# Re-spacing the per-turn task schedule: where the projections, output transposes, maxima and ScalarE rounding passes sit among the 32 key-tile steps

A Trainium2 kernel in raw Bass, reviewed for correctness before it was run.

## The reference

~~~python
import numpy as np
import jax
import jax.numpy as jnp
def _softmax(x, axis=-1):
    return jax.nn.softmax(x, axis=axis)
def _gelu(x):
    return jax.nn.gelu(x, approximate=True)
def _silu(x):
    return jax.nn.silu(x)
def _sigmoid(x):
    return jax.nn.sigmoid(x)
def _layernorm(x, axis=-1, eps=1e-5):
    m = jnp.mean(x, axis=axis, keepdims=True)
    v = jnp.var(x, axis=axis, keepdims=True)
    return (x - m) / jnp.sqrt(v + eps)
def _scatter_add(tgt, idx, src, axis=0):
    return tgt.at[idx].add(src)
def _segment_sum(src, seg, n):
    return jax.ops.segment_sum(src, seg, n)
kernel_name = 'mk_conv_seq_d2_conv_nchw256_842cee'
def setup_inputs(seed: int = 0):
    np.random.seed(seed)
    _w = jnp.asarray
    def _rec_inputs():
        import jax
        import jax.numpy as jnp
        _gk = jax.random.key(seed)
        x = -0.0002928 + 1 * jax.random.normal(jax.random.fold_in(_gk, 1), (4, 256, 64, 64), jnp.float32)
        return x
    x = _rec_inputs()
    def _L0_conv_setup():
        import jax, jax.numpy as jnp
        import numpy as np
        B, C, H, W = (4, 256, 64, 64)
        CQK = C // 8
        key = jax.random.key(seed)
        ks = jax.random.split(key, 5)
        x = jax.random.normal(ks[0], (B, C, H, W), dtype=jnp.float32)
        Wq = jax.random.normal(ks[1], (CQK, C), dtype=jnp.float32) * (1.0 / np.sqrt(C))
        Wk = jax.random.normal(ks[2], (CQK, C), dtype=jnp.float32) * (1.0 / np.sqrt(C))
        Wv = jax.random.normal(ks[3], (C, C), dtype=jnp.float32) * (1.0 / np.sqrt(C))
        Wo = jax.random.normal(ks[4], (C, C), dtype=jnp.float32) * (1.0 / np.sqrt(C))
        gamma = jnp.ones((1,), dtype=jnp.float32)
        return {'x': x, 'Wq': Wq, 'Wk': Wk, 'Wv': Wv, 'Wo': Wo, 'gamma': gamma}
    _L0_conv_all = _L0_conv_setup()
    _L0_conv_in = {k: v for k, v in _L0_conv_all.items() if k in ('Wq', 'Wk', 'Wv', 'Wo', 'gamma', )}
    del _L0_conv_all
    def _L1_conv_setup():
        import jax, jax.numpy as jnp
        import numpy as np
        EPS = 1e-05
        def _bn(x, gamma, beta, mean, var):
            scale = gamma * jax.lax.rsqrt(var + EPS)
            return (x - mean[:, None, None]) * scale[:, None, None] + beta[:, None, None]
        def _prelu(x, alpha):
            a = alpha[0]
            return jnp.where(x >= 0, x, a * x)
        def _up2_nearest(x):
            return jnp.repeat(jnp.repeat(x, 2, axis=2), 2, axis=3)
        key = jax.random.key(seed)
        ks = jax.random.split(key, 12)
        B, C, H, W = (8, 256, 192, 192)
        x = jax.random.normal(ks[0], (B, C, H, W), dtype=jnp.float32)
        mag_w = jax.random.normal(ks[1], (C, C), dtype=jnp.float32) * (1.0 / np.sqrt(C))
        mag_b = jax.random.normal(ks[2], (C,), dtype=jnp.float32) * 0.01
        phase_w = jax.random.normal(ks[3], (2 * C, 2 * C), dtype=jnp.float32) * (1.0 / np.sqrt(2 * C))
        phase_b = jax.random.normal(ks[4], (2 * C,), dtype=jnp.float32) * 0.01
        mag_gamma = jnp.ones((C,), jnp.float32)
        mag_beta = jnp.zeros((C,), jnp.float32)
        mag_mean = jax.random.normal(ks[5], (C,), dtype=jnp.float32) * 0.1
        mag_var = jax.random.uniform(ks[6], (C,), jnp.float32, 0.5, 1.5)
        phase_gamma = jnp.ones((2 * C,), jnp.float32)
        phase_beta = jnp.zeros((2 * C,), jnp.float32)
        phase_mean = jax.random.normal(ks[7], (2 * C,), dtype=jnp.float32) * 0.1
        phase_var = jax.random.uniform(ks[8], (2 * C,), jnp.float32, 0.5, 1.5)
        alpha = jnp.full((1,), 0.25, jnp.float32)
        return {'x': x, 'mag_w': mag_w, 'mag_b': mag_b, 'phase_w': phase_w, 'phase_b': phase_b, 'mag_gamma': mag_gamma, 'mag_beta': mag_beta, 'mag_mean': mag_mean, 'mag_var': mag_var, 'phase_gamma': phase_gamma, 'phase_beta': phase_beta, 'phase_mean': phase_mean, 'phase_var': phase_var, 'alpha': alpha}
    _L1_conv_all = _L1_conv_setup()
    _L1_conv_in = {k: v for k, v in _L1_conv_all.items() if k in ('mag_w', 'mag_b', 'phase_w', 'phase_b', 'mag_gamma', 'mag_beta', 'mag_mean', 'mag_var', 'phase_gamma', 'phase_beta', 'phase_mean', 'phase_var', 'alpha', )}
    del _L1_conv_all
    return {
        "x": x,
        "L0_conv_Wq": _L0_conv_in["Wq"],
        "L0_conv_Wk": _L0_conv_in["Wk"],
        "L0_conv_Wv": _L0_conv_in["Wv"],
        "L0_conv_Wo": _L0_conv_in["Wo"],
        "L0_conv_gamma": _L0_conv_in["gamma"],
        "L1_conv_mag_w": _L1_conv_in["mag_w"],
        "L1_conv_mag_b": _L1_conv_in["mag_b"],
        "L1_conv_phase_w": _L1_conv_in["phase_w"],
        "L1_conv_phase_b": _L1_conv_in["phase_b"],
        "L1_conv_mag_gamma": _L1_conv_in["mag_gamma"],
        "L1_conv_mag_beta": _L1_conv_in["mag_beta"],
        "L1_conv_mag_mean": _L1_conv_in["mag_mean"],
        "L1_conv_mag_var": _L1_conv_in["mag_var"],
        "L1_conv_phase_gamma": _L1_conv_in["phase_gamma"],
        "L1_conv_phase_beta": _L1_conv_in["phase_beta"],
        "L1_conv_phase_mean": _L1_conv_in["phase_mean"],
        "L1_conv_phase_var": _L1_conv_in["phase_var"],
        "L1_conv_alpha": _L1_conv_in["alpha"],
    }
def reference(x, L0_conv_Wq, L0_conv_Wk, L0_conv_Wv, L0_conv_Wo, L0_conv_gamma, L1_conv_mag_w, L1_conv_mag_b, L1_conv_phase_w, L1_conv_phase_b, L1_conv_mag_gamma, L1_conv_mag_beta, L1_conv_mag_mean, L1_conv_mag_var, L1_conv_phase_gamma, L1_conv_phase_beta, L1_conv_phase_mean, L1_conv_phase_var, L1_conv_alpha):
    import jax
    import jax.numpy as jnp
    def _L0_conv_ref(x, Wq, Wk, Wv, Wo, gamma):
        import jax, jax.numpy as jnp
        import numpy as np
        B, C, H, W = (4, 256, 64, 64)
        CQK = C // 8
        b, c, h, w = x.shape
        n = h * w
        xf = x.reshape(b, c, n)
        q = jnp.einsum('qc,bcn->bqn', Wq, xf)
        k = jnp.einsum('qc,bcn->bqn', Wk, xf)
        v = jnp.einsum('vc,bcn->bvn', Wv, xf)
        scale = 1.0 / jnp.sqrt(jnp.asarray(q.shape[1], dtype=x.dtype))
        attn = jnp.einsum('bqn,bqm->bnm', q, k) * scale
        attn = jax.nn.softmax(attn, axis=-1)
        out = jnp.einsum('bvm,bnm->bvn', v, attn)
        out = out.reshape(b, c, h, w)
        out = jnp.einsum('oc,bchw->bohw', Wo, out)
        return gamma[0] * out + x
    def _L1_conv_ref(x, mag_w, mag_b, phase_w, phase_b, mag_gamma, mag_beta, mag_mean, mag_var, phase_gamma, phase_beta, phase_mean, phase_var, alpha):
        import jax, jax.numpy as jnp
        import numpy as np
        EPS = 1e-05
        def _bn(x, gamma, beta, mean, var):
            scale = gamma * jax.lax.rsqrt(var + EPS)
            return (x - mean[:, None, None]) * scale[:, None, None] + beta[:, None, None]
        def _prelu(x, alpha):
            a = alpha[0]
            return jnp.where(x >= 0, x, a * x)
        def _up2_nearest(x):
            return jnp.repeat(jnp.repeat(x, 2, axis=2), 2, axis=3)
        B, C, H, W = x.shape
        ph, pw = (H // 8, W // 8)
        nP = ph * pw
        p = x.reshape(B, C, ph, 8, pw, 8).transpose(0, 2, 4, 1, 3, 5).reshape(B * nP, C, 8, 8)
        low = p.reshape(B * nP, C, 4, 2, 4, 2).mean(axis=(3, 5))
        high = p - _up2_nearest(low)
        low = jnp.einsum('oc,nchw->nohw', mag_w, low) + mag_b[:, None, None]
        low = _prelu(_bn(low, mag_gamma, mag_beta, mag_mean, mag_var), alpha)
        hs = jnp.concatenate([high, jnp.roll(high, 1, axis=2)], axis=1)
        hs = jnp.einsum('oc,nchw->nohw', phase_w, hs) + phase_b[:, None, None]
        hs = _prelu(_bn(hs, phase_gamma, phase_beta, phase_mean, phase_var), alpha)
        high = hs[:, :C]
        out = _up2_nearest(low) + high
        out = out.reshape(B, ph, pw, C, 8, 8).transpose(0, 3, 1, 4, 2, 5).reshape(B, C, H, W)
        return out
    def _gn(v, G=32, eps=1e-5):
        B_, C_, H_, W_ = v.shape
        g = v.reshape(B_, G, C_ // G, H_, W_)
        m = jnp.mean(g, axis=(2, 3, 4), keepdims=True)
        s = jnp.var(g, axis=(2, 3, 4), keepdims=True)
        return ((g - m) / jnp.sqrt(s + eps)).reshape(v.shape)
    def _ln_c(v, eps=1e-6):
        m = jnp.mean(v, axis=1, keepdims=True)
        s = jnp.var(v, axis=1, keepdims=True)
        return (v - m) / jnp.sqrt(s + eps)
    def _ln_t(v, eps=1e-5):
        m = jnp.mean(v, axis=-1, keepdims=True)
        s = jnp.var(v, axis=-1, keepdims=True)
        return (v - m) / jnp.sqrt(s + eps)
    def _to_tokens(v):
        B_, C_, H_, W_ = v.shape
        return v.reshape(B_, C_, H_ * W_).transpose(0, 2, 1)
    def _from_tokens(t, like):
        B_, C_, H_, W_ = like.shape
        return t.transpose(0, 2, 1).reshape(B_, C_, H_, W_)
    x = _L0_conv_ref(x, L0_conv_Wq, L0_conv_Wk, L0_conv_Wv, L0_conv_Wo, L0_conv_gamma)
    x = _L1_conv_ref(x, L1_conv_mag_w, L1_conv_mag_b, L1_conv_phase_w, L1_conv_phase_b, L1_conv_mag_gamma, L1_conv_mag_beta, L1_conv_mag_mean, L1_conv_mag_var, L1_conv_phase_gamma, L1_conv_phase_beta, L1_conv_phase_mean, L1_conv_phase_var, L1_conv_alpha)
    return x
_drawn_inputs = setup_inputs
def setup_inputs(seed=0):
    import zlib
    import numpy as np
    out = dict(_drawn_inputs(seed))
    spreads = {'L1_conv_mag_gamma': (1.0, 0.2),
     'L1_conv_mag_beta': (0.0, 0.1),
     'L1_conv_phase_gamma': (1.0, 0.2),
     'L1_conv_phase_beta': (0.0, 0.1)}
    factors = {'L1_conv_mag_b': 6.008, 'L1_conv_phase_b': 6.689}
    for name, (base, spread) in spreads.items():
        noise = np.random.default_rng([zlib.crc32(name.encode()), seed]).standard_normal(out[name].shape)
        drawn = base * np.exp(spread * noise) if base else spread * noise
        out[name] = jnp.asarray(drawn.astype(out[name].dtype))
    for name, factor in factors.items():
        out[name] = (out[name] * factor).astype(out[name].dtype)
    return out
~~~

## The kernel before

This version passed the check below.

Parts that the change does not touch are left out, as marked.

~~~python
import concourse.bass as bass
from concourse import mybir
from contextlib import ExitStack
B, C, HW = 4, 256, 64 * 64
DQK = 32
CT = C // 128
CH = 512
NCH = HW // CH
MT = HW // 128
SUB = CH // 128
ALL = B * NCH
ROWS, WID = CH // 64, 64
LOWN = CH // 4
SCALE = DQK ** -0.5
EPS = 1e-5
SHIFT = 9.0
UW = C + 1
LEAD = 2
ROUND_A, ROUND_B, ROUND_CONV, NEGATIVE = 6, 8, 13, 23
DOUBLE = (5, 9, 13, 22, 25)
TASKS = {t: [] for t in range(MT)}
TASKS[0] += [("q",), ("k",)]
TASKS[1] += [("u", 0)]
TASKS[2] += [("u", 1)]
TASKS[3] += [("y", 0)]
TASKS[4] += [("y", 1)]
TASKS[17] += [("low",)]
TASKS[18] += [("high", 0)]
TASKS[20] += [("high", 1)]
MAXIMA = [(j, m) for j in range(SUB) for m in range(NCH)]
_left = list(MAXIMA)
for _t in range(2, 29):
    for _ in range(2 if _t in DOUBLE else 1):
        TASKS[_t].append(("max",) + _left.pop(0))
assert not _left
TASKS[29] += [("negmax",)]
NTASK = sum(len(v) for v in TASKS.values())
assert NTASK % 2 == 0
NUMBERED = {}
_n = 0
for _t in range(MT):
    NUMBERED[_t] = []
    for _task in TASKS[_t]:
        NUMBERED[_t].append((_n, _task))
        _n += 1
TAIL = [("y", 0), ("y", 1), ("low",), ("high", 0), ("high", 1)]
NUMBER = {task: n for tasks in NUMBERED.values() for n, task in tasks}
FIRST = [("wu", 0), ("wu", 1), ("q",)] + [("max",) + jm for jm in MAXIMA] + [("negmax",)]
assert len(FIRST) % 2 == 0 and NUMBER[("negmax",)] == NTASK - 1
A_FIRST, B_FIRST = 6, 5
def attention_conv(nc, x, wqk, wv, wo, phase_w, mag_w, params, gamma, alpha, out):
    f32, f32r, f16 = mybir.dt.float32, mybir.dt.float32r, mybir.dt.float16
    ALU, ACT, AX = mybir.AluOpType, mybir.ActivationFunctionType, mybir.AxisListType
    ds = bass.ds
    x_v = x.rearrange("b (t p) (k n) -> b k p t n", p=128, n=CH)
    out_v = out.rearrange("b (t p) (k n) -> b k p t n", p=128, n=CH)
    ctx = ExitStack()
    with ctx:
        def sb(name, shape, dt=f32):
            return ctx.enter_context(nc.sbuf_tensor(name, shape, dt))
        def sem(name):
            return ctx.enter_context(nc.semaphore(name))
        kst = sb("kst", [128, 2 * HW], f32r)
        uh = [sb(f"uh{i}", [128, MT, UW], f16) for i in range(2)]
        ul = [sb(f"ul{i}", [128, MT, C], f16) for i in range(2)]
        wq = [sb(f"wq{i}", [128, CT, 3 * DQK], f32r) for i in range(2)]
        wk = [sb(f"wk{i}", [128, CT, 3 * DQK], f32r) for i in range(2)]
        wu = [sb(f"wu{i}", [128, CT, C], f32r) for i in range(2)]
        wp = [sb(f"wp{i}", [128, 2 * CT, C], f32r) for i in range(2)]
        wm = [sb(f"wm{i}", [128, CT, C], f32r) for i in range(2)]
        ident = sb("ident", [128, 128])
        par = sb("par", [128, 5, 2, CT])
        var = sb("var", [128, 2, CT])
        half = sb("half", [128, 2, CT])
        spare = sb("spare", [128, 2])
        quarter = sb("quarter", [128, 1])
        rstd = sb("rstd", [128, 2, CT])
        bnA = sb("bnA", [128, 2, CT])
        bnB = sb("bnB", [128, 2, CT])
        al1 = sb("al1", [128, 1])
        gam = sb("gam", [128, 1])
        losel = sb("losel", [128, 1])
        amax = sb("amax", [128, B, NCH])
        bnd = sb("bnd", [128, 1 + CT])
        bndall = sb("bndall", [128, 1 + CT])
        prod = sb("prod", [128, 1])
        uscale = sb("uscale", [128, 1])
        ogain = sb("ogain", [128, 1])
        xa, xb, xr = sb("xa", [128, CT, CH]), sb("xb", [128, CT, CH]), sb("xr", [128, CT, CH])
        xah, xal = sb("xah", [128, CT, CH], f32r), sb("xal", [128, CT, CH], f32r)
        xbh, xbl = sb("xbh", [128, CT, CH], f32r), sb("xbl", [128, CT, CH], f32r)
        qst = sb("qst", [96, CH], f32r)
        qcur = sb("qcur", [128, CH], f32r)
        pmax = sb("pmax", [128, SUB, NCH])
        nmax = sb("nmax", [128, SUB])
        nhi = sb("nhi", [128, CH], f32r)
        p32 = sb("p32", [128, 2, CH])
        ph, pl = sb("ph", [128, 4, CH], f16), sb("pl", [128, 4, CH], f16)
        oraw = sb("oraw", [128, SUB, UW])
        rs = sb("rs", [128, SUB])
        on = sb("on", [128, SUB, C])
        y = sb("y", [128, CT, ROWS, WID])
        pair = sb("pair", [128, CT, ROWS, WID // 2])
        low4 = sb("low4", [128, CT, ROWS // 2, WID // 2])
        low = sb("low", [128, CT, LOWN])
        high = sb("high", [128, CT, ROWS, WID])
        hh, hl = [sb(n, [128, CT, ROWS + 1, WID], f32r) for n in ("hh", "hl")]
        lh, ll = [sb(n, [128, CT, LOWN], f32r) for n in ("lh", "ll")]
        zlow, zlneg = sb("zlow", [128, CT, LOWN]), sb("zlneg", [128, CT, LOWN])
        z, zneg = sb("z", [128, CT, CH]), sb("zneg", [128, CT, CH])
        wraw_p = z[:, :, :].rearrange("p t n -> p (t n)").rearrange("p (t n) -> p t n", n=C)
        wraw_m = zneg[:, 0, :].rearrange("p (t n) -> p t n", n=C)
        wraw_v = zneg[:, 1, :].rearrange("p (t n) -> p t n", n=C)
        wraw_o = on[:, 0:CT, :]
        wraw_qk = high[:, 0, 0:CT, :]
        scan = ul[1][:, :, :].rearrange("p m n -> p (m n)").bitcast(f32).rearrange("p (s t n) -> p s t n", s=B, t=CT)
        O = [ctx.enter_context(nc.psum_tensor(f"O{i}", [128, 512], f32)) for i in range(SUB)]
        S = [ctx.enter_context(nc.psum_tensor(f"S{i}", [128, 512], f32)) for i in range(2)]
        M = [ctx.enter_context(nc.psum_tensor(f"M{i}", [128, 512], f32)) for i in range(2)]
        PK = [[O[0], O[1], O[2]], [O[3], S[0], S[1]]]
        w_loaded, par_loaded = sem("w_loaded"), sem("par_loaded")
        scan_loaded, scanned = [sem(f"scan_loaded{b}") for b in range(B)], sem("scanned")
        xa_loaded, xb_loaded, xr_loaded = sem("xa_loaded"), sem("xb_loaded"), sem("xr_loaded")
        a_hi, b_hi = sem("a_hi"), sem("b_hi")
        a_split, b_split = sem("a_split"), sem("b_split")
        consts, pool_step = sem("consts"), sem("pool_step")
        w_hi, w_split, wu_hi = sem("w_hi"), sem("w_split"), sem("wu_hi")
        bound, reduced, scaled, dstep = sem("bound"), sem("reduced"), sem("scaled"), sem("dstep")
        var_ready, bn_ready = sem("var_ready"), sem("bn_ready")
        proj_filled, proj_hi, proj_free = sem("proj_filled"), sem("proj_hi"), sem("proj_free")
        m_filled = [sem("m0_filled"), sem("m1_filled")]
        m_free = [sem("m0_free"), sem("m1_free")]
        q_hi, k_hi, u_hi = sem("q_hi"), sem("k_hi"), sem("u_hi")
        nmax_ready, nhi_ready = sem("nmax_ready"), sem("nhi_ready")
        s_filled, probs_ready, lo_ready, pv_done = sem("s_filled"), sem("probs_ready"), sem("lo_ready"), sem("pv_done")
        o01_out, o23_out, rs_step, on_ready = sem("o01_out"), sem("o23_out"), sem("rs_step"), sem("on_ready")
        pairs_ready, low_ready, high_ready = sem("pairs_ready"), sem("low_ready"), sem("high_ready")
        hh_ready, conv_in = sem("hh_ready"), sem("conv_in")
        zneg_ready = sem("zneg_ready")
        prelu_ready, out_ready, out_stored = sem("prelu_ready"), sem("out_ready"), sem("out_stored")
        low4_ready, rstd_ready, banks_set, pmax_reduced = sem("low4_ready"), sem("rstd_ready"), sem("banks_set"), sem("pmax_reduced")
        FB = len(FIRST) // 2
        UB = NTASK // 2
        def use(g, n):
            return FB + UB * g + n // 2
        def emptied(eng, g, task):
            n = NUMBER[task] if g is not ALL else TAIL.index(task)
            eng.wait_ge(m_free[n % 2], use(g, n) + 1)
        def turns(eng, turn):
            with eng.Fori(0, B // 2) as pair_i:
                for parity in range(2):
                    with eng.Fori(0, NCH) as c:
                        turn(pair_i * (2 * NCH) + parity * NCH + c, parity, c)
        block = ctx.enter_context(nc.Block())
        @block.sync
        def _(sp):
            sp.dma_start(wraw_v, wv.rearrange("(t p) n -> p t n", p=128)).then_inc(w_loaded, 16)
            sp.dma_start(wraw_o, wo.rearrange("(t p) n -> p t n", p=128)).then_inc(w_loaded, 16)
            sp.dma_start(wraw_qk, wqk.rearrange("(t p) n -> p t n", p=128)).then_inc(w_loaded, 16)
            sp.dma_start(wraw_p, phase_w.rearrange("(t p) n -> p t n", p=128)).then_inc(w_loaded, 16)
            sp.dma_start(wraw_m, mag_w.rearrange("(t p) n -> p t n", p=128)).then_inc(w_loaded, 16)
            sp.dma_start(par[:, :, :, :], params).then_inc(par_loaded, 16)
            sp.dma_start(gam[:, :], gamma.partition_broadcast(128)).then_inc(par_loaded, 16)
            sp.dma_start(al1[:, :], alpha.partition_broadcast(128)).then_inc(par_loaded, 16)
            loads = [[(0, c) for c in (*range(0, NCH, 2), 0, 1)], [(0, c) for c in range(1, NCH, 2)] + [(1, 0)]]
            def load(i, buf, loaded, split, chunks):
                if i:
                    sp.wait_ge(split, i)
                sp.dma_start(buf[:, :, :], x_v[chunks[i]]).then_inc(loaded, 16)
            load(0, xa, xa_loaded, a_split, loads[0])
            load(0, xb, xb_loaded, b_split, loads[1])
            for b in range(B):
                sp.dma_start(scan[:, b, :, :], x_v[b, 0]).then_inc(scan_loaded[b], 16)
            with sp.Fori(1, NCH) as i:
                for b in range(B):
                    sp.wait_ge(scanned, B * i)
                    sp.dma_start(scan[:, b:b + 1, :, :], x_v[b:b + 1, ds(i, 1)].rearrange("b k p t n -> p (b k) t n")).then_inc(scan_loaded[b], 16)
            for i in range(1, A_FIRST):
                load(i, xa, xa_loaded, a_split, loads[0])
                if i < B_FIRST:
                    load(i, xb, xb_loaded, b_split, loads[1])
            sp.dma_start(xr[:, :, :], x_v[B - 1, NCH - 1]).then_inc(xr_loaded, 16)
            def turn(g, parity, c):
                emptied(sp, g, ("y", 1))
                sp.dma_start(xr[:, :, :], x_v[ds(g // NCH, 1), ds(g % NCH, 1)]).then_inc(xr_loaded, 16)
                sp.wait_ge(a_split, A_FIRST + g)
                gq = (g + 2) % ALL
                sp.dma_start(xa[:, :, :], x_v[ds(gq // NCH, 1), ds(gq % NCH, 1)]).then_inc(xa_loaded, 16)
                sp.wait_ge(b_split, B_FIRST + g)
                gk = (g + 1 + NCH) % ALL
                sp.dma_start(xb[:, :, :], x_v[ds(gk // NCH, 1), ds(gk % NCH, 1)]).then_inc(xb_loaded, 16)
                sp.wait_ge(out_ready, g + 2)
                gp = (g + (ALL - 1)) % ALL
                sp.dma_start(out_v[ds(gp // NCH, 1), ds(gp % NCH, 1)], z[:, :, :]).then_inc(out_stored, 16)
            turns(sp, turn)
            sp.wait_ge(out_ready, ALL + 2)
            sp.dma_start(out_v[B - 1, NCH - 1], z[:, :, :]).then_inc(out_stored, 16)
            sp.wait_ge(out_stored, 16 * (ALL + 2))
            sp.wait_ge(xa_loaded, 16 * (A_FIRST + ALL))
            sp.wait_ge(xb_loaded, 16 * (B_FIRST + ALL))
        @block.tensor
        def _(pe):
            def wide(bank, stat, mov, last=None):
                products = [(a, b) for pa, pb in ((0, 0), (0, 1), (1, 0)) for a, b in zip(stat[pa], mov[pb])]
                for i, (a, b) in enumerate(products):
                    ins = nc.tensor.matmul(bank, a, b, start=(i == 0), stop=(i == len(products) - 1))
                return ins
            def project_rows(bank, w, xs):
                return wide(bank[0:3 * DQK, :], [[w[v][:, t, :] for t in range(CT)] for v in range(2)],
                            [[xs[v][:, t, :] for t in range(CT)] for v in range(2)])
            def project_u(bank, xs, half_i):
                for m in range(2):
                    px = slice((2 * half_i + m) * 128, (2 * half_i + m + 1) * 128)
                    ins = wide(bank[:, m * C:(m + 1) * C], [[xs[v][:, t, px] for t in range(CT)] for v in range(2)],
                               [[wu[v][:, t, :] for t in range(CT)] for v in range(2)])
                return ins
            def project(bank, kind, hf, xs):
                if kind == "u":
                    return project_u(bank, xs, hf)
                return project_rows(bank, wk if kind == "k" else wq, xs)
            def transposed(bank, h):
                for j in range(SUB):
                    ins = nc.tensor.transpose(bank[:, j * 128:(j + 1) * 128], on[:, j, h * 128:(h + 1) * 128], ident[:, :])
                return ins
            def low_conv(bank):
                for o in range(CT):
                    ins = wide(bank[:, o * LOWN:(o + 1) * LOWN],
                               [[wm[v][:, t, o * 128:(o + 1) * 128] for t in range(CT)] for v in range(2)],
                               [[(lh, ll)[v][:, t, :] for t in range(CT)] for v in range(2)])
                return ins
            def high_conv(bank, oh):
                return wide(bank[:, :], [[wp[v][:, s * CT + t, oh * 128:(oh + 1) * 128] for s in range(2) for t in range(CT)]
# ... lines 233 to 348 left out
        def _(act):
# ... lines 350 to 419 left out
            def turn(g, parity, c):
# ... lines 421 to 424 left out
                for t in range(MT):
# ... lines 426 to 437 left out
                    if t == 0:
                        probabilities(g, LEAD)
                    if t == ROUND_A:
                        act.wait_ge(xa_loaded, (g + A_FIRST + 1) * 16)
                        nc.scalar.activation(xah[:, :, :], xa[:, :, :], ACT.Copy).then_inc(a_hi, 1)
                    if t == ROUND_B:
                        act.wait_ge(xb_loaded, (g + B_FIRST + 1) * 16)
                        nc.scalar.activation(xbh[:, :, :], xb[:, :, :], ACT.Copy).then_inc(b_hi, 1)
                    if t == ROUND_CONV:
                        round_conv(g)
            turns(act, turn)
# ... lines 449 to 459 left out
        def _(dve):
# ... lines 461 to 615 left out
            def turn(g, parity, c):
# ... lines 617 to 619 left out
                for t in range(MT):
# ... lines 621 to 624 left out
                    for n, task in NUMBERED[t]:
                        take(n, task, g, parity, c)
                    if t == NEGATIVE:
                        negative_parts(g)
                dve.wait_ge(s_filled, MT * g + MT)
# ... lines 630 to 639 left out
        def _(pool):
# ... lines 641 to 650 left out
            HR = ROWS // 2
# ... lines 652 to 711 left out
def kernel(**inputs):
# ... lines 713 to 730 left out
    for name, v in laid.items():
        v = np.ascontiguousarray(v)
        arrays[f"in_{name}"] = v
        args.append(nc.dram_tensor(f"in_{name}", v.shape, mybir.dt.from_np(v.dtype), kind="ExternalInput").ap())
    args.append(nc.dram_tensor("out_y", (B, C, HW), mybir.dt.float32, kind="ExternalOutput").ap())
# ... lines 736 to 739 left out
~~~

## The change

Each turn walks 32 key tiles, with projections, output transposes, score maxima and convolutions slotted in as tasks that alternate between the two `M` banks. The change gives `u` and especially `y` later steps, so that TensorE reaches the transposes after the normalised output is ready. The maxima are spread over steps 4 to 28 with seven doubled steps. The input and convolution rounding passes on ScalarE are re-spaced around the moved tasks.

~~~diff
--- before.py
+++ after.py
@@ -15,22 +15,22 @@
 EPS = 1e-5
 SHIFT = 9.0
 UW = C + 1
 LEAD = 2
-ROUND_A, ROUND_B, ROUND_CONV, NEGATIVE = 6, 8, 13, 23
-DOUBLE = (5, 9, 13, 22, 25)
+ROUND_A, ROUND_B, ROUND_CONV, NEGATIVE = 5, 8, 14, 23
+DOUBLE = (9, 11, 13, 15, 22, 25, 27)
 TASKS = {t: [] for t in range(MT)}
 TASKS[0] += [("q",), ("k",)]
-TASKS[1] += [("u", 0)]
-TASKS[2] += [("u", 1)]
-TASKS[3] += [("y", 0)]
-TASKS[4] += [("y", 1)]
+TASKS[2] += [("u", 0)]
+TASKS[3] += [("u", 1)]
+TASKS[6] += [("y", 0)]
+TASKS[7] += [("y", 1)]
 TASKS[17] += [("low",)]
 TASKS[18] += [("high", 0)]
 TASKS[20] += [("high", 1)]
 MAXIMA = [(j, m) for j in range(SUB) for m in range(NCH)]
 _left = list(MAXIMA)
-for _t in range(2, 29):
+for _t in range(4, 29):
     for _ in range(2 if _t in DOUBLE else 1):
         TASKS[_t].append(("max",) + _left.pop(0))
 assert not _left
 TASKS[29] += [("negmax",)]
~~~

## The check

The check is the build for the chip, then a run in the instruction-level simulator with its race detector on. The run must end, and the outputs must be finite and agree with the reference within bounds. The ways it can end:

A. it passes
B. a data race: two accesses to the same memory (SBUF, PSUM or DRAM) that nothing orders, a PSUM bank conflict among them
C. a semaphore race: a wait that different increments can meet, or an increment or clear that is not ordered with a wait and can change what the wait sees
D. deadlock or hang: instructions wait on each other for ever, whether the build finds the cycle, the simulator stops, or the run times out
E. NaN or inf turns up in an output or on the way
F. wrong values: finite, but they differ from the reference by more than the check allows
G. a read of memory that was never written or still holds another tile's data, or an access out of bounds
H. the build refuses the kernel: no space, an operand or instruction that the hardware rules do not allow, or a check of the builder such as low-precision accumulation
I. the chip stops the program with an error

## The review, before the run

**Task counts.** `range(4, 29)` gives 25 steps and `DOUBLE` adds 7, so all 32 maxima are placed and `assert not _left` holds. All seven doubled steps lie inside the range. `NTASK` stays 42, `UB` 21 and `FB` 18, and `negmax` is still last. No shape, dtype or allocation changes, so the build rules and numerics are as before.

**M banks.** The new numbers are q 0, k 1, u 2 and 3, two maxima 4 and 5, `("y",0)` 6, a max 7, `("y",1)` 8. `emptied(sp, g, ("y", 1))` becomes `m_free[0] >= 18 + 21g + 5`. Tasks 0, 2, 4, 6 and 8 are the five bank-0 frees of the turn up to and including y1, so the value is exact. The tail uses `TAIL.index`, which is unchanged.

**WAR on `xah` and `xbh`.** q reads `xah` at step 0, and k and u read `xbh` by step 3. ScalarE overwrites them at steps 5 and 8, after exponentials whose scores TensorE issued later than those tasks. That looks ordered.

**Data order of the maxima.** They start later than before and q and k stay at step 0, so their inputs have more time. `y` is rewritten later in the turn, which helps its readers from the previous turn.

**`ROUND_CONV`.** It moves one step later while y moves three. ScalarE may wait longer at step 14, but y at 7 is well before it and no cycle shows.

**Least trusted place: `ROUND_A` against y1, through the sync queue.** In turn g, ScalarE at `t == ROUND_A` runs `act.wait_ge(xa_loaded, (g + A_FIRST + 1) * 16)`. The prologue issues 6 loads of `xa` and each turn issues one. At g = 0 the wait is for 112 and the prologue supplies only 96, so this turn's own load is needed.

The sync turn issues that load only after `emptied(sp, g, ("y", 1))` and the `xr` reload. So the rounding needs y1 of the same turn to be drained.

- Before: y1 was drained at step 4 and `ROUND_A` was 6, so the dependency pointed backwards in the schedule.
- After: y1 is drained at step 7 and `ROUND_A` is 5. ScalarE at step 5 waits for work that belongs to steps 6 and 7.

ScalarE's run-ahead decides whether this closes into a cycle. `if t == 0: probabilities(g, LEAD)` indicates that its step t makes tile t+2. At the step-5 wait it has therefore made tiles up to 7, and tile 8 comes behind the wait in its in-order stream.

TensorE may still reach its step 7: scores for tile 9 reuse the S bank of tile 7, and PV of tile 7 has its probabilities. VectorE is the tight link. It drains y through `take(n, task, g, parity, c)`, after a hidden per-step block.

That block most likely makes the low parts `pl` from `p32` and `ph`. Step constants exist only for ScalarE and VectorE, which suggests GpSimd has no per-tile loop. If VectorE's step t handles tile t+LEAD, as ScalarE's does, y0 at step 6 sits behind tile 8 and y1 at step 7 behind tile 9. The cycle is then:

1. ScalarE waits for `xa_loaded`.
2. Sync waits for `m_free[0]` from y1.
3. VectorE waits for probabilities of tile 8.
4. Tile 8 is queued behind ScalarE's wait.

A lead of one tile also locks, at step 7 on tile 8. Only if VectorE handles tile t itself does it scrape through, with tile 7 just made. Even then ScalarE stalls for y1 plus a DMA, whose fixed cost the Trainium skill ("DMA: Bandwidth & Descriptors") puts near 2 µs.

`ROUND_B` at 8 comes after y1 at 7, so it costs a stall at most. The visible code offers no other path that issues the `xa` load earlier.

Chances: A 27%, B 5%, C 2%, D 60%, E 1%, F 3%, G 1%, H 1%, I 0%.

Forecast: D

## The result

The version deadlocked.

~~~text
DeadlockException: Deadlock detected!
simulate(): machine quiescent with 11 timeline(s) still parked — deadlock:
  core 0 I-2449: parked on SemWait { wait: SyncWait { sync_type: semaphore, id: 107, ant_name: Some("xa_loaded"), wait_mode: sem_ge_reg, wait_value: None, wait_reg: Some("Activation_tmp_2446") }, receive_overhead_ns: 8 }
  core 0 I-2451: parked on DeviceAcquire { device: Engine { engine: Activation, component: WAIT_STAGE }, role: OTHER, parts: DeviceParts { mask: 65535, mode: 0 } }
  core 0 I-3425: parked on SemWait { wait: SyncWait { sync_type: semaphore, id: 138, ant_name: Some("probs_ready"), wait_mode: sem_ge_reg, wait_value: None, wait_reg: Some("DVE_tmp_3422") }, receive_overhead_ns: 7 }
  core 0 I-3427: parked on DeviceAcquire { device: Engine { engine: DVE, component: WAIT_STAGE }, role: OTHER, parts: DeviceParts { mask: 65535, mode: 0 } }
  core 0 I-4032: parked on SemWait { wait: SyncWait { sync_type: semaphore, id: 130, ant_name: Some("m0_free"), wait_mode: sem_ge_reg, wait_value: None, wait_reg: Some("Pool_tmp_4029") }, receive_overhead_ns: 35 }
  core 0 I-4033: parked on DeviceAcquire { device: Engine { engine: Pool, component: WAIT_STAGE }, role: OTHER, parts: DeviceParts { mask: 65535, mode: 0 } }
  core 0 I-4035: parked on DeviceAcquire { device: Engine { engine: Pool, component: WAIT_STAGE }, role: OTHER, parts: DeviceParts { mask: 65535, mode: 0 } }
  core 0 I-4196: parked on SemWait { wait: SyncWait { sync_type: semaphore, id: 130, ant_name: Some("m0_free"), wait_mode: sem_ge_reg, wait_value: None, wait_reg: Some("SP_tmp_134") }, receive_overhead_ns: 0 }
  core 0 I-755: parked on DeviceAcquire { device: Engine { engine: PE, component: WAIT_STAGE }, role: OTHER, parts: DeviceParts { mask: 65535, mode: 0 } }
  core 0 I-755: parked on SemWait { wait: SyncWait { sync_type: semaphore, id: 138, ant_name: Some("probs_ready"), wait_mode: sem_ge_reg, wait_value: None, wait_reg: Some("PE_tmp_752") }, receive_overhead_ns: 29 }
  core 0 I-757: parked on DeviceAcquire { device: Engine { engine: PE, component: WAIT_STAGE }, role: OTHER, parts: DeviceParts { mask: 65535, mode: 0 } }
  Core 0: SP waits for ACT, ACT waits for SP.
  The program has branches, so an instruction said to be still to come may never run.
  Core 0: SP is stuck at I-4196 (FusedRegOps, just before kernel.py:185): m0_free (Sem130) is 22 and must be >= 23. ACT I-2586 (Activation, kernel.py:413) would add 1, but comes 76 instructions after I-2449, where ACT is stuck; 44 more instructions would add to it.
[cut]
~~~

## The repair

A later version passed the same check. Against the failing version:

~~~diff
--- before.py
+++ after.py
@@ -10,19 +10,19 @@
 SUB = CH // 128
 ALL = B * NCH
 ROWS, WID = CH // 64, 64
 LOWN = CH // 4
 SCALE = DQK ** -0.5
 EPS = 1e-5
 SHIFT = 9.0
 UW = C + 1
 LEAD = 2
-ROUND_A, ROUND_B, ROUND_CONV, NEGATIVE = 5, 8, 14, 23
+ROUND_A, ROUND_B, ROUND_CONV, NEGATIVE = 9, 11, 14, 23
 DOUBLE = (9, 11, 13, 15, 22, 25, 27)
 TASKS = {t: [] for t in range(MT)}
 TASKS[0] += [("q",), ("k",)]
 TASKS[2] += [("u", 0)]
 TASKS[3] += [("u", 1)]
 TASKS[6] += [("y", 0)]
 TASKS[7] += [("y", 1)]
 TASKS[17] += [("low",)]
 TASKS[18] += [("high", 0)]
@@ -175,26 +175,26 @@
                 for b in range(B):
                     sp.wait_ge(scanned, B * i)
                     sp.dma_start(scan[:, b:b + 1, :, :], x_v[b:b + 1, ds(i, 1)].rearrange("b k p t n -> p (b k) t n")).then_inc(scan_loaded[b], 16)
             for i in range(1, A_FIRST):
                 load(i, xa, xa_loaded, a_split, loads[0])
                 if i < B_FIRST:
                     load(i, xb, xb_loaded, b_split, loads[1])
             sp.dma_start(xr[:, :, :], x_v[B - 1, NCH - 1]).then_inc(xr_loaded, 16)
             def turn(g, parity, c):
-                emptied(sp, g, ("y", 1))
-                sp.dma_start(xr[:, :, :], x_v[ds(g // NCH, 1), ds(g % NCH, 1)]).then_inc(xr_loaded, 16)
                 sp.wait_ge(a_split, A_FIRST + g)
                 gq = (g + 2) % ALL
                 sp.dma_start(xa[:, :, :], x_v[ds(gq // NCH, 1), ds(gq % NCH, 1)]).then_inc(xa_loaded, 16)
                 sp.wait_ge(b_split, B_FIRST + g)
                 gk = (g + 1 + NCH) % ALL
                 sp.dma_start(xb[:, :, :], x_v[ds(gk // NCH, 1), ds(gk % NCH, 1)]).then_inc(xb_loaded, 16)
+                emptied(sp, g, ("y", 1))
+                sp.dma_start(xr[:, :, :], x_v[ds(g // NCH, 1), ds(g % NCH, 1)]).then_inc(xr_loaded, 16)
                 sp.wait_ge(out_ready, g + 2)
                 gp = (g + (ALL - 1)) % ALL
                 sp.dma_start(out_v[ds(gp // NCH, 1), ds(gp % NCH, 1)], z[:, :, :]).then_inc(out_stored, 16)
             turns(sp, turn)
             sp.wait_ge(out_ready, ALL + 2)
             sp.dma_start(out_v[B - 1, NCH - 1], z[:, :, :]).then_inc(out_stored, 16)
             sp.wait_ge(out_stored, 16 * (ALL + 2))
             sp.wait_ge(xa_loaded, 16 * (A_FIRST + ALL))
             sp.wait_ge(xb_loaded, 16 * (B_FIRST + ALL))
~~~

## Which parts matter

Each of these was run through the same check:

- only the part of the repair at lines 19 to 19 (from `ROUND_A, ROUND_B, ROUND_CONV, NEGATIVE = 5, 8, 14, 23`) of the failing version: passed the check
- only the part of the repair at lines 184 to 185 (from `emptied(sp, g, ("y", 1))`) of the failing version: deadlocked, as before
- only the part of the repair at lines 192 to 192 (from `sp.wait_ge(out_ready, g + 2)`) of the failing version: deadlocked, as before

## Why

The fault is the constant `ROUND_A`, set to 5 in a change that also moved `("y", 1)` from step 4 to step 7.

**What ScalarE waits for.** At `t == ROUND_A` ScalarE runs `act.wait_ge(xa_loaded, (g + A_FIRST + 1) * 16)`. For g = 0 that is 7 × 16 = 112. The prologue issues `xa` loads 0 to 5, which give 6 × 16 = 96. Only the `xa` load of sync turn 0 can supply the rest.

**What the sync queue waits for.** In the turn, `emptied(sp, g, ("y", 1))` stands first, then the `xr` load, then the `a_split` wait and the `xa` load. `("y", 1)` now has number 8. The wait on `m_free[0]` is for `use(g, n) + 1` = 18 + 21g + 4 + 1, which is 23 at g = 0. The message says "m0_free (Sem130) is 22 and must be >= 23", at an instruction "just before kernel.py:185", the `xr` load. So the sync queue is in turn 0 and has not reached its `xa` load.

**How the cycle closes.** By the kernel's numbering, 22 is the 18 uses of `FIRST` plus tasks 0, 2, 4 and 6. The free of task 8 is missing. In schedule order ScalarE's wait stands in step 5, and y1 is a task of step 7.

Everything ScalarE does after step 5 is queued behind the wait. VectorE and TensorE are both parked on `probs_ready`, and GpSimd is parked on `m0_free`. The tool also names a ScalarE instruction that would add 1 to `m0_free` but "comes 76 instructions after I-2449, where ACT is stuck". The sync queue therefore waits for work behind ScalarE's wait, and ScalarE waits for a load behind the sync queue's wait.

The version before had y1 at step 4 and `ROUND_A` at 6, so the rounding stood after the task it depended on.

**The repair.** The line `ROUND_A, ROUND_B, ROUND_CONV, NEGATIVE = 9, 11, 14, 23` passes alone. It puts the rounding two steps after y1 again, the same distance as before the change. That removes the cycle; it does not hide it from the check. It does not remove the dependency of the `xa` load on y1.

The two pieces of the sync-queue edit each deadlocked alone, and neither piece alone is the move:

- With only the added lines, the early `emptied` still stands before the `xa` load, so the same cycle remains.
- With only the removed lines, the turn no longer reloads `xr` at all. A reader waiting on `xr_loaded` would then starve, which is the likely reason, but that run's message is not printed.

The passing run with line 19 alone shows that the move is not needed. Whether the whole move with `ROUND_A` at 5 would pass was not run. It takes y1 of the same turn out of the path to the `xa` load and leaves `sp.wait_ge(a_split, A_FIRST + g)` in front of it.

**What stays open.**

- Line 19 changes `ROUND_A` and `ROUND_B` together. `ROUND_A` at 9 with `ROUND_B` kept at 8 was not run.
- The code that frees y1 is left out. It may be VectorE's `take`, the ScalarE line the tool names, or something that waits on one of them.
- Which tile's probabilities VectorE and TensorE were waiting for is not shown.

## On a chip

Yes, it would hang there too: the cycle is made of semaphore waits in in-order streams, and nothing in it depends on the simulator. The Trainium skill ("Debugging Trainium Hangs") lists an unsatisfiable set of semaphore waits as a kernel-level cause of hangs; no run on a chip is shown.

## The review in hindsight

The review chose D and named the cause. The deciding step was the count "At g = 0 the wait is for 112 and the prologue supplies only 96", followed by the order in the sync turn and the comparison of y1 at step 7 with `ROUND_A` at 5. Its threshold of 18 + 21g + 5 gives the 23 in the message.

Its middle link is weaker. For the case that VectorE's step t handles tile t+LEAD, it wrote "y0 at step 6 sits behind tile 8", but `m0_free` at 22 means that task 6, y0, had been freed. Its other variant, "A lead of one tile also locks, at step 7 on tile 8", fits that count better, though no run pins the tile.

"It drains y through `take(n, task, g, parity, c)`" rests on lines left out. The tool names a ScalarE instruction among those that would add to `m0_free`, so the engine that frees y1 is not settled.

"`ROUND_B` at 8 comes after y1 at 7, so it costs a stall at most" was not tested: the passing repair moved both constants in one line.

## What to carry to other kernels

When tasks move to other steps of a software-pipelined loop, list every wait in each in-order queue and check that nothing it needs stands behind that same wait, directly or through the waits of the other engines involved. Follow the chain through the DMA queue as well: a load placed after a wait for a task inherits that task's step. Count the prologue's increments against the first trip's threshold, because that shows whether the wait needs work from the same trip. An increment that stands behind a wait in its own stream cannot help to satisfy it.
